# A change to a kernel

A Trainium2 kernel in raw Bass. Each change is traced through the code before it is run; then its result is given, and at the end why.

## The inputs

The reference program's inputs, by name, type and shape:

~~~text
x: float32 [2, 128, 256]
ctx_2048: float32 [2, 2048, 256]
L0_xattn_Wq: float32 [256, 256]
L0_xattn_bq: float32 [256]
L0_xattn_Wkv: float32 [256, 512]
L0_xattn_bkv: float32 [512]
L0_xattn_Wp: float32 [256, 256]
L0_xattn_bp: float32 [256]
L0_attn_qkv_w: float32 [768, 256]
L0_attn_q_norm_w: float32 [256]
L0_attn_k_norm_w: float32 [256]
L0_attn_qk_scale: float32 [256, 2]
L0_attn_qk_offset: float32 [256, 2]
L0_attn_lr_w: float32 [12, 256]
L0_attn_lr_b: float32 [12]
L0_attn_w0: float32 [4, 64, 64]
L0_attn_w1: float32 [4, 64, 64]
L0_attn_w2: float32 [4, 64, 64]
L0_attn_ttt_norm_w: float32 [64]
L0_attn_o_proj_w: float32 [256, 256]
L0_ffn_gate_w: float32 [704, 256]
L0_ffn_up_w: float32 [704, 256]
L0_ffn_down_w: float32 [256, 704]
L0_ffn_gate_s: float32 [704]
L0_ffn_up_s: float32 [704]
L0_ffn_down_s: float32 [256]
~~~

## The kernel

This version passes the check below. Parts that the changes do not touch are left out, as marked.

~~~python
from contextlib import ExitStack
import numpy as np
import concourse.bass as bass
from concourse import mybir
F32 = mybir.dt.float32
BF16 = mybir.dt.bfloat16
FP16 = mybir.dt.float16
I8 = mybir.dt.int8
ALU = mybir.AluOpType
ACT = mybir.ActivationFunctionType
AX = mybir.AxisListType
P = 128
B, S, C = 2, 128, 256
H, HD = 16, 16
KEYS = 2 * 2048
CHUNK = 64
TILES = 2
C2 = C // P
PARTS = 3
ROWS = 2 * PARTS * HD
PAIRS = H // 2
BLKS = KEYS // P
GRP = 4
NGRP = BLKS // GRP
KC = 1024
NKC = KEYS // KC
CB = KC // P
PER = 2 * TILES * NKC
NFW, FD = 4, 64
INTER = 704
IB = 6
LAG_V = 9
SLOTS = [k % 3 for k in range(PER - 1)] + [1]
USED = [next(d for d in range(1, PER) if SLOTS[(k - d) % PER] == SLOTS[k]) for k in range(PER)]
OFF = 1024.0
NEG = -1.0e30
LR_BIAS = float(np.log(np.expm1(0.001)))
ROW_SIZES = [("bkv", 2 * C), ("bq", C), ("bp", C)]
LATE_SIZES = [("qn_w", C), ("kn_w", C), ("qk_scale", 2 * C),
             ("qk_off", 2 * C), ("lr_b", 3 * NFW), ("ttt_w", C), ("down_s", C)]
ROW_AT = {}
# ... lines 42 to 45 left out
NROW = _at
# ... lines 47 to 50 left out
NLATE = _at
TAIL_SEMS = ("oT_ps oT x2_ps var2 rstd2 xn2 xT_ps xT qkv_ps vB_ps ss msq rqk vsb qk rope thf thv sqf ss64 r64 fqk fv "
# ... lines 53 to 55 left out
def perceiver_layer(nc, x, ctxT, Wq, Wkv, Wp, rows, ident, identh, qmask, Wqkv, Wo, W02, W1, W1T, Wgate, Wup,
                    Wdown, late_rows, cols, rope, causal, out):
    with ExitStack() as ctx:
        def sb(name, shape, dt=F32):
            return ctx.enter_context(nc.sbuf_tensor(name, shape, dt))
        def psum(name, shape, dt=F32):
            return ctx.enter_context(nc.psum_tensor(name, shape, dt))
        def sem(name):
            return ctx.enter_context(nc.semaphore(name))
        khatT = sb("khatT", [P, PAIRS, KEYS], BF16)
        work = sb("work", [P, 2, KEYS])
        half = GRP * C
        ctx_in = [work[:, 0, s * 1024:(s + 1) * 1024].rearrange("p (c t) -> p c t", c=C2) for s in range(2)]
        kf = [work[:, 0, 2048 + s * half:2048 + (s + 1) * half] for s in range(2)]
        khat = [work[:, 1, s * half:(s + 1) * half] for s in range(2)]
        krem = [work[:, 1, 2048 + s * half:2048 + (s + 1) * half] for s in range(2)]
        vf = sb("vf", [P, BLKS, C])
        vint = sb("vint", [P, BLKS, C], FP16)
        moff = sb("moff", [P, P], FP16)
        front = sb("front", [P, 2048])
        wkv = front[:, 0:C2 * 2 * C].rearrange("p (c n) -> p c n", c=C2)
        wq = front[:, 1024:1024 + C2 * C].rearrange("p (c n) -> p c n", c=C2)
        kint = front[:, 1536:2048].bitcast(I8).rearrange("p (s k) -> p s k", s=2)
        vsum = front[:].bitcast(FP16).rearrange("p (m c) -> p m c", c=C)
        packed = sb("packed", [P, 2, GRP, H, PARTS, HD], BF16)
        levT = sb("levT", [P, 4, CB, P], FP16)
        v8 = packed[:].rearrange("p s b h a d -> p (s b h a d)").bitcast(I8)[:, 0:BLKS * C].rearrange("p (b c) -> p b c", c=C)
        lev = packed[:].rearrange("p s b h a d -> p (s b h a d)").bitcast(FP16)[:, 0:4 * KC].rearrange("p (s k) -> p s k", s=4)
        wp = sb("wp", [P, C2, C])
        vec = sb("vec", [P, NROW])
        idf = sb("idf", [P, P])
        idb = sb("idb", [P, P], BF16)
        qm = sb("qm", [P, 2])
        xs = sb("xs", [P, TILES, C])
        xn = sb("xn", [P, TILES, C])
        xnT = sb("xnT", [P, C2, TILES * P])
        qf = sb("qf", [P, TILES, C])
        qi = sb("qi", [P, TILES * C], I8)
        qpk = sb("qpk", [P, TILES, H, PARTS, HD], BF16)
        qz = sb("qz", [P, PAIRS, 2, TILES * P], BF16)
        qfT = qf[:].rearrange("p t c -> p (t c)").rearrange("p (c t) -> p c t", c=C2)
        st = sb("st", [P, TILES, 6])
        mv = sb("mv", [P, TILES, 2])
        rstd = sb("rstd", [P, TILES])
        expo = sb("expo", [P, 16])
        kam = sb("kam", [P, 3, GRP * H])
        qam = sb("qam", [P, 3, TILES * H])
        vam = levT[:].rearrange("p s m q -> p (s m q)").bitcast(F32).rearrange("p (g c) -> p g c", g=NGRP)
        vmax = sb("vmax", [P, C])
        vcol = sb("vcol", [P, 2, C2])
        vbc = sb("vbc", [P, 2, C])
        smax = sb("smax", [P, 4, NKC])
        nbias = sb("nbias", [P, 4, NKC])
        ntop = sb("ntop", [P, 4])
        fac = sb("fac", [P, 4, NKC])
        fac255 = sb("fac255", [P, 4, NKC])
        esum = sb("esum", [P, 4, NKC])
        psums = sb("psums", [P, 4, NKC])
        den = sb("den", [P, 4, 2])
        oall = sb("oall", [P, TILES, C])
        lw = vf[:].rearrange("p b c -> p (b c)")
        keysm = khatT[:].rearrange("p j k -> p (j k)").bitcast(F32)
        exps = work[:].rearrange("p s k -> p (s k)")
        spare = vint[:].rearrange("p b c -> p (b c)").bitcast(F32)
        taken = {}
        def take(region, n):
            a = taken.get(id(region), 0)
            taken[id(region)] = a + n
            assert a + n <= region.shape[1], (a + n, region.shape)
            return region[:, a:a + n]
        NQ = 3 * C + 3 * NFW
# ... lines 127 to 158 left out
        PT = take(exps, 2 * H * P)
        kM = take(spare, 2 * 8 * B * S)
        hdn, bq_ = PT[:, 0:IB * 256], PT[:, 2048:2048 + IB * 256]
        small = sb("small", [P, 256])
        psS = psum("psS", [P, 3, KC])
        psT = psS[:, 2, :].rearrange("p (s k) -> p s k", s=2)
        psO = psum("psO", [P, 2, 512])
        kvps = [psS[:, s // 2, 512 * (s % 2):512 * (s % 2) + 512] for s in range(4)]
        x_in, w_in, id_in = sem("x_in"), sem("w_in"), sem("id_in")
        wkv_in, vec_in = sem("wkv_in"), sem("vec_in")
        ctx_sem = [sem("ctx_in0"), sem("ctx_in1")]
        kv_ps, kv_evac = sem("kv_ps"), sem("kv_evac")
        khat_ok, hi_ok, rem_ok, mid_ok, split_ok = (sem(n) for n in ("khat_ok", "hi_ok", "rem_ok", "mid_ok", "split_ok"))
        kT_ps, kT_evac = sem("kT_ps"), sem("kT_evac")
        dve_seq, pool_seq, act_seq = sem("dve_seq"), sem("pool_seq"), sem("act_seq")
        expo_ok, var_ok, rstd_ok, xn_ok = sem("expo_ok"), sem("var_ok"), sem("rstd_ok"), sem("xn_ok")
        xnT_ps, xnT_ok, q_ps, qpk_ok, qT_ps, qz_ok = (sem(n) for n in ("xnT_ps", "xnT_ok", "q_ps", "qpk_ok", "qT_ps", "qz_ok"))
        vmax_ok, vmaxT_ps, vcol_ok, vbc_ps, v8_ok, vint_ok = (sem(n) for n in ("vmax_ok", "vmaxT_ps", "vcol_ok", "vbc_ps", "v8_ok", "vint_ok"))
        s_ps, smax_ok, nbias_ok, exp_ok = sem("s_ps"), sem("smax_ok"), sem("nbias_ok"), sem("exp_ok")
        den_seq = sem("den_seq")
        ntop_ok, fac_ok, fac255_ok, lev_ok = sem("ntop_ok"), sem("fac_ok"), sem("fac255_ok"), sem("lev_ok")
        levT_in = [sem("levT_in%d" % n) for n in range(4)]
        pv_ps, o_ok, vsum_ok, moff_ok, sp_step = (sem(n) for n in ("pv_ps", "o_ok", "vsum_ok", "moff_ok", "sp_step"))
        oall_ok = sem("oall_ok")
        out_done = sem("out_done")
        act_step, pool_step = sem("act_step"), sem("pool_step")
        def row(name):
            a, b = ROW_AT[name]
            return vec[:, a:b]
        def over(ap, n):
            return ap.unsqueeze(2).to_broadcast([ap.shape[0], ap.shape[1], n])
        class Chain:
            def __init__(self, eng, s):
                self.eng, self.s, self.n, self.base = eng, s, 0, 0
            def __call__(self, ins):
                self.n += 1
                ins.then_inc(self.s, 1)
                self.eng.wait_ge(self.s, self.base + self.n)
            def loop(self, i, first, steps):
                self.start, self.steps, self.count = self.n, steps, None
                self.base = (i - first) * steps
            def leave(self, iterations):
                assert self.n - self.start == self.steps, (self.n - self.start)
                self.base, self.n = 0, self.start + self.steps * iterations
        def lrow(name):
            a, b = ROW_AT[name]
            return lvec[:, a:b]
        banks = [psS[:, s // 2, 512 * (s % 2):512 * (s % 2) + 512] for s in range(4)] + \
                [psT[:, 0, :], psT[:, 1, :], psO[:, 0, :], psO[:, 1, :]]
        late_w, late_v = sem("late_w"), sem("late_v")
        L = {n: sem("t_" + n) for n in TAIL_SEMS}
        block = ctx.enter_context(nc.Block())
        @block.sync
        def _(sp):
            sp.dma_start(wkv, Wkv.rearrange("(c p) n -> p c n", p=P)).then_inc(wkv_in, 16)
            def load(i, s):
                g = 2 * i + s
                sp.dma_start(ctx_in[s], ctxT.rearrange("(c p) (g t) -> g p c t", p=P, g=NGRP)[g]).then_inc(ctx_sem[s], 16)
# ... lines 217 to 237 left out
            def turn_levels(j, k):
                n = j * PER + k
                sp.wait_ge(lev_ok, n + 1)
                sp.sem_inc(sp_step, 1)
                if not (isinstance(j, int) and j == 0 and k < 4):
                    sp.wait_ge(pv_ps, n - 3)
                    sp.sem_inc(sp_step, 1)
                sp.dma_start_transpose(levT[:, k % 4, :, :], lev[:, k % 4, :]).then_inc(levT_in[k % 4], 16)
            for k in range(PER):
                turn_levels(0, k)
            with sp.Fori(1, PAIRS) as j:
                for k in range(PER):
                    turn_levels(j, k)
            sp.wait_ge(s_ps, 2 * PER)
            sp.dma_start(lvec, late_rows.to_broadcast([P, NLATE])).then_inc(late_v, 16)
            sp.dma_start(colv, cols).then_inc(late_v, 16)
# ... lines 254 to 261 left out
        def _(pe):
            def project(i, s):
                g = i * 2 + s
                pe.wait_ge(ctx_sem[s], (i + 1) * 16)
                for b in range(GRP):
                    if not (isinstance(i, int) and i == 0 and s == 0):
                        pe.wait_ge(kv_evac, (g - 1) * GRP + (b + 1))
                    for c in range(C2):
                        last = nc.tensor.matmul(kvps[b], ctx_in[s][:, c, b * P:(b + 1) * P], wkv[:, c, :],
                                                start=(c == 0), stop=(c == C2 - 1))
                    last.then_inc(kv_ps, 1)
            def turn_keys(g, s):
                pe.wait_ge(split_ok, g + 1)
                for b in range(GRP):
                    pe.wait_ge(kT_evac, g * GRP + b + 1)
                    bank = psT[0:ROWS, b % 2, :].bitcast(BF16)
                    for j in range(PAIRS):
                        last = nc.tensor.transpose(
                            bank[:, j * P:(j + 1) * P],
                            packed[:, s, b, 2 * j:2 * j + 2, :, :].rearrange("p h a d -> p (h a d)"), idb[:])
                    last.then_inc(kT_ps, 1)
# ... lines 283 to 323 left out
            def scores(j, k):
                n = j * PER + k
                sub, t, c = k // (TILES * NKC), k // NKC % TILES, k % NKC
                if not (isinstance(j, int) and j == 0 and k < 3):
                    pe.wait_ge(exp_ok, n - USED[k] + 1)
                for m in range(2):
                    last = nc.tensor.matmul(psS[:, SLOTS[k], m * 512:(m + 1) * 512],
                                            qz[0:ROWS, j, sub, t * P:(t + 1) * P],
                                            khatT[0:ROWS, j, c * KC + m * 512:c * KC + (m + 1) * 512],
                                            start=True, stop=True)
                last.then_inc(s_ps, 1)
            def values(j, k):
                sub, tile, c = k // (TILES * NKC), k // NKC, k % NKC
                pe.wait_ge(levT_in[k % 4], (j * (PER // 4) + k // 4 + 1) * 16)
                if c == 0 and not (isinstance(j, int) and j == 0 and tile < 2):
                    pe.wait_ge(o_ok, j * (2 * TILES) + tile - 1)
                if isinstance(j, int) and j == 0 and k == 0:
                    pe.wait_ge(vint_ok, NGRP)
# ... lines 342 to 351 left out
                last.then_inc(pv_ps, 1)
            def pair(j, first):
                for k in range(PER):
                    scores(j, k)
                    if k >= LAG_V:
                        values(j, k - LAG_V)
                    elif not first:
                        values(j - 1, k - LAG_V + PER)
# ... lines 360 to 364 left out
            def turn4(dst, src, done):
                for t in range(TILES):
                    for c in range(C2):
                        last = nc.tensor.transpose(dst[:, c * 256 + t * P:c * 256 + (t + 1) * P], src(t, c), idf[:])
                last.then_inc(done, 1)
            def dense(dst, srcT, w, done):
                for t in range(TILES):
                    for c in range(C2):
                        last = nc.tensor.matmul(dst[:, t * C:(t + 1) * C], srcT[:, c, t * P:(t + 1) * P], w[:, c, :],
                                                start=(c == 0), stop=(c == C2 - 1))
                last.then_inc(done, 1)
# ... lines 376 to 433 left out
            def self_scores(t):
                keys = (t + 1) * CHUNK
                for q4 in range(4):
                    for b in range(B):
                        dst = (banks[q4] if t == 1 else banks[q4 // 2][:, (q4 % 2) * 256:(q4 % 2) * 256 + 256])
                        last = nc.tensor.matmul(dst[b * CHUNK:(b + 1) * CHUNK, :],
                                                qaT[:, q4 // 2, t * P + b * CHUNK:t * P + (b + 1) * CHUNK],
                                                kMv[:, q4 // 2, (q4 % 2) * 4:(q4 % 2) * 4 + 4, b, 0:keys],
                                                start=True, stop=True)
                last.then_inc(L["score_ps"], 1)
# ... lines 444 to 527 left out
        def _(dve):
# ... lines 529 to 535 left out
            link(last)
            nc.vector.tensor_scalar(rstd[:], mv[:, :, 1], 1e-5, None, ALU.add).then_inc(var_ok, 1)
            dve.wait_ge(rstd_ok, 1)
            for t in range(TILES):
# ... lines 540 to 543 left out
            def keys(i, s):
                g = i * 2 + s
                for b in range(GRP):
                    dve.wait_ge(kv_ps, g * GRP + b + 1)
                    if b == 0 and not (isinstance(i, int) and i == 0):
                        dve.wait_ge(rem_ok, g - 1)
                    nc.vector.tensor_tensor(kf[s][:, b * C:(b + 1) * C], kvps[b][:, 0:C], row("bkv")[:, 0:C], ALU.add)
                    nc.vector.tensor_tensor(vf[:, bass.ds(g * GRP + b, 1), :], kvps[b][:, C:2 * C].unsqueeze(1),
                                            row("bkv")[:, C:2 * C].unsqueeze(1), ALU.add).then_inc(kv_evac, 1)
                dve.wait_ge(kv_evac, (g + 1) * GRP)
                link(nc.vector.tensor_reduce(kam[:, 0, :], kf[s].rearrange("p (m d) -> p m d", d=HD), AX.X, ALU.max,
                                             apply_absolute_value=True))
                link(nc.vector.tensor_scalar(kam[:, 1, :], kam[:, 0, :], 1.0 / 127.0, 1e-8, ALU.mult, ALU.max))
                link(nc.vector.reciprocal(kam[:, 2, :], kam[:, 1, :]))
                link(nc.vector.tensor_tensor(kint[:, s, :].rearrange("p (m d) -> p m d", d=HD),
                                             kf[s].rearrange("p (m d) -> p m d", d=HD), over(kam[:, 2, :], HD), ALU.mult))
                nc.vector.tensor_tensor(khat[s].rearrange("p (m d) -> p m d", d=HD),
                                        kint[:, s, :].rearrange("p (m d) -> p m d", d=HD),
                                        over(kam[:, 1, :], HD), ALU.mult).then_inc(khat_ok, 1)
                link(nc.vector.tensor_reduce(vam[:, bass.ds(g, 1), :].rearrange("p o f -> p (o f)"), vf[:, bass.ds(g * GRP, GRP), :].rearrange("p b f -> p f b"),
                                             AX.X, ALU.max, apply_absolute_value=True))
            keys(0, 0)
            keys(0, 1)
            dve.wait_ge(q_ps, 1)
            link(nc.vector.tensor_tensor(qf[:], psO[:, 1, :].rearrange("p (t c) -> p t c", t=TILES),
                                         row("bq").unsqueeze(1).to_broadcast([P, TILES, C]), ALU.add))
            qv = qf[:].rearrange("p t (h d) -> p (t h) d", d=HD)
            link(nc.vector.tensor_scalar(qf[:], qf[:], HD ** -0.5, None, ALU.mult))
            link(nc.vector.tensor_reduce(qam[:, 0, :], qv, AX.X, ALU.max, apply_absolute_value=True))
            link(nc.vector.tensor_scalar(qam[:, 1, :], qam[:, 0, :], 1.0 / 127.0, 1e-8, ALU.mult, ALU.max))
            link(nc.vector.reciprocal(qam[:, 2, :], qam[:, 1, :]))
            link(nc.vector.tensor_tensor(qi[:].rearrange("p (m d) -> p m d", d=HD), qv, over(qam[:, 2, :], HD), ALU.mult))
            for a in range(PARTS):
                last = nc.vector.tensor_copy(qpk[:, :, :, a, :].rearrange("p t h d -> p (t h) d"),
                                             qi[:].rearrange("p (m d) -> p m d", d=HD))
            last.then_inc(qpk_ok, 1)
            nc.vector.tensor_tensor(xs[:], xs[:], row("bp").unsqueeze(1).to_broadcast([P, TILES, C]), ALU.add)
            with dve.Fori(1, NGRP // 2) as i:
                link.loop(i, 1, 2 * 5)
                keys(i, 0)
                keys(i, 1)
            link.leave(NGRP // 2 - 1)
            nc.vector.tensor_reduce(vmax[:], vam[:].rearrange("p g f -> p f g"), AX.X, ALU.max).then_inc(vmax_ok, 1)
            dve.wait_ge(vmaxT_ps, 1)
            link(nc.vector.tensor_reduce(vcol[:, 0, :], psO[:, 0, 0:C].rearrange("p (c t) -> p c t", c=C2), AX.X, ALU.max))
            link(nc.vector.tensor_scalar(vcol[:, 0, :], vcol[:, 0, :], 1.0 / 127.0, 1e-8, ALU.mult, ALU.max))
            nc.vector.reciprocal(vcol[:, 1, :], vcol[:, 0, :]).then_inc(vcol_ok, 1)
            dve.wait_ge(vbc_ps, 1)
            link(nc.vector.tensor_copy(vbc[:], psO[:, 1, :].rearrange("p (k c) -> p k c", k=2)))
            def score_max(j, k):
                n = j * PER + k
                sub, t, c = k // (TILES * NKC), k // NKC % TILES, k % NKC
                dve.wait_ge(s_ps, n + 1)
                nc.vector.tensor_reduce(smax[:, k // NKC, c:c + 1], psS[:, SLOTS[k], :], AX.X, ALU.max).then_inc(smax_ok, 1)
                dve.wait_ge(smax_ok, n + 1)
                h = j * 2 + sub
                nc.vector.tensor_scalar(nbias[:, k // NKC, c:c + 1], smax[:, k // NKC, c:c + 1],
                                        qam[:, 1, bass.ds(h + t * H, 1)], -1.0, ALU.mult, ALU.mult).then_inc(nbias_ok, 1)
                if c == NKC - 1:
                    dve.wait_ge(nbias_ok, n + 1)
                    nc.vector.tensor_reduce(ntop[:, k // NKC:k // NKC + 1], nbias[:, k // NKC, :], AX.X,
                                            ALU.min).then_inc(ntop_ok, 1)
            def factors(j, tile):
                T = j * (2 * TILES) + tile
                dve.wait_ge(fac_ok, T + 1)
                nc.vector.tensor_scalar(fac255[:, tile, :], fac[:, tile, :], 255.0, None, ALU.mult).then_inc(fac255_ok, 1)
                dve.wait_ge(fac255_ok, T + 1)
                nc.vector.tensor_tensor(psums[:, tile, :], fac255[:, tile, :], esum[:, tile, :], ALU.mult).then_inc(den_seq, 1)
                dve.wait_ge(den_seq, T * 3 + 1)
                nc.vector.tensor_reduce(den[:, tile, 0:1], psums[:, tile, :], AX.X, ALU.add).then_inc(den_seq, 1)
                dve.wait_ge(den_seq, T * 3 + 2)
                nc.vector.reciprocal(den[:, tile, 1:2], den[:, tile, 0:1]).then_inc(den_seq, 1)
            def normalise(j, tile):
                T = j * (2 * TILES) + tile
                sub, t = tile // TILES, tile % TILES
                dve.wait_ge(pv_ps, (T + 1) * NKC)
                dve.wait_ge(den_seq, T * 3 + 3)
                nc.vector.tensor_scalar(oall[:, t, bass.ds(j * 2 * HD + sub * HD, HD)], psO[:, tile % 2, 0:HD],
                                        den[:, tile, 1:2], None, ALU.mult).then_inc(o_ok, 1)
            LAG_N = LAG_V + NKC
            def pair(j, first):
                for k in range(PER):
                    score_max(j, k)
                    if first and k < NGRP:
                        nc.vector.tensor_tensor(v8[:, k * GRP:(k + 1) * GRP, :], vf[:, k * GRP:(k + 1) * GRP, :],
                                                vbc[:, 1:2, :].to_broadcast([P, GRP, C]), ALU.mult).then_inc(v8_ok, 1)
                    if k % NKC == 0:
                        if k >= NKC:
                            factors(j, k // NKC - 1)
                        elif not first:
                            factors(j - 1, 2 * TILES - 1)
                    if k % NKC == LAG_N % NKC:
                        if k >= LAG_N:
                            normalise(j, (k - LAG_N) // NKC)
                        elif not first:
                            normalise(j - 1, (k - LAG_N + PER) // NKC)
            dve.wait_ge(kT_ps, BLKS)
            pair(0, True)
            with dve.Fori(1, PAIRS) as j:
                pair(j, False)
            factors(PAIRS - 1, 2 * TILES - 1)
            for k in range(PER, PER + LAG_V + 1):
                if k % NKC == LAG_N % NKC:
                    normalise(PAIRS - 1, (k - LAG_N) // NKC)
            dve.wait_ge(o_ok, H * TILES)
            nc.vector.tensor_tensor(oall[:], oall[:], vbc[:, 0:1, :].to_broadcast([P, TILES, C]), ALU.mult).then_inc(oall_ok, 1)
            TT, TS, STT = nc.vector.tensor_tensor, nc.vector.tensor_scalar, nc.vector.scalar_tensor_tensor
            def norm(n):
                for t in range(TILES):
                    last = nc.vector.bn_stats(st[:, t, :], xs[:, t, :])
                link(last)
                for t in range(TILES):
                    last = nc.vector.bn_aggr(mv[:, t, :], st[:, t, :])
                link(last)
                TS(rstd[:], mv[:, :, 1], 1e-5, None, ALU.add).then_inc(L["var%d" % n], 1)
                dve.wait_ge(L["rstd%d" % n], 1)
                for t in range(TILES):
                    last = TS(xn[:, t, :], xs[:, t, :], mv[:, t, 0:1], rstd[:, t:t + 1], ALU.subtract, ALU.mult)
                last.then_inc(L["xn%d" % n], 1)
# ... lines 663 to 669 left out
            link(TS(msq, msq, 1.0 / C, 1e-6, ALU.mult, ALU.add))
            dve.sem_inc(L["msq"], 1)
            dve.wait_ge(L["rqk"], 1)
            for t in range(TILES):
# ... lines 674 to 681 left out
            link(TT(ft, ft, per_tile(lrow("qk_off")), ALU.add))
            dve.sem_inc(L["thf"], 1)
            dve.wait_ge(L["thv"], 1)
            link(STT(fv, thv, 1.0, vT0, ALU.add, ALU.mult))
            TS(fv, fv, 0.5, None, ALU.mult).then_inc(L["fv"], 1)
            z, az, sp_ = small[:, 56:68], small[:, 68:80], small[:, 80:92]
            link(TT(z, banks[4][:, C:NQ - 2 * C], lrow("lr_b"), ALU.add))
            link(TS(z, z, LR_BIAS, None, ALU.add))
            link(TS(az, z, -1.0, None, ALU.mult))
            link(TT(az, az, z, ALU.max))
            dve.sem_inc(L["ls1"], 1)
            dve.wait_ge(L["thf"], 2)
            link(STT(f, th, 1.0, f, ALU.add, ALU.mult))
            dve.sem_inc(L["sqf"], 1)
            dve.wait_ge(L["sqf"], 2)
            link(nc.vector.tensor_reduce(r64, th.rearrange("p (m d) -> p m d", d=FD), AX.X, ALU.add))
            link(TS(r64, r64, 4e-12, None, ALU.add))
            dve.sem_inc(L["ss64"], 1)
            dve.wait_ge(L["r64"], 1)
            fm = f.rearrange("p (m d) -> p m d", d=FD)
# ... lines 702 to 704 left out
            for m in range(0, 8, 2):
                for half in range(2):
                    last = TS(kMv[:, half, m].rearrange("p b t c -> p t b c"),
                              banks[1][:, half * 256:(half + 1) * 256].rearrange("p (t b c) -> p t b c", t=TILES, b=B),
                              colv[:, 2 * IB + m:2 * IB + m + 1], None, ALU.mult)
                last.then_inc(L["kM"], 1)
            dve.wait_ge(L["fT_ps"], 1)
            link(nc.vector.tensor_copy(fT[:, 0:4, :].rearrange("p w t -> p (w t)"), banks[2]))
            nc.vector.tensor_copy(fT[:, 4:8, :].rearrange("p w t -> p (w t)"), banks[3]).then_inc(L["fT"], 1)
            dve.wait_ge(L["ls3"], 1)
            link(TS(z, z, 0.0, None, ALU.max))
            link(TT(z, z, sp_, ALU.add))
            lr = z.rearrange("p (k h) -> p k h", k=3)
# ... lines 718 to 736 left out
            def shift(t):
                keys = (t + 1) * CHUNK
                e = (exs[:, 1024:3072] if t == 1 else exs[:, 0:1024]).rearrange("p (h s) -> p h s", h=H)
                ps = psS[:].rearrange("p a k -> p (a k)")[:, 0:H * keys].rearrange("p (h s) -> p h s", h=H)
                mask = caus[:, P - keys:P].unsqueeze(1).to_broadcast([P, H, keys])
                mx = small[:, 96 + t * H:96 + (t + 1) * H]
                link(STT(e, ps, HD ** -0.5, mask, ALU.mult, ALU.add))
                dve.sem_inc(L["shifted"], 1)
                link(nc.vector.tensor_reduce(mx, e, AX.X, ALU.max))
                TT(e, e, over(mx, keys), ALU.subtract).then_inc(L["ls4"], 1)
# ... lines 747 to 763 left out
            for n, t in enumerate((1, 0)):
                dve.wait_ge(L["exps"], n + 1)
                e = (exs[:, 1024:3072] if t == 1 else exs[:, 0:1024]).rearrange("p (h s) -> p h s", h=H)
                link(nc.vector.tensor_reduce(sums[:, t * H:(t + 1) * H], e, AX.X, ALU.add))
            link(nc.vector.reciprocal(sums, sums))
            orr = small[:, 128:136]
            dve.wait_ge(L["osq"], 1)
            link(nc.vector.tensor_reduce(orr, osq.rearrange("p (m d) -> p m d", d=FD), AX.X, ALU.add))
            link(TS(orr, orr, 1.0 / FD, 1e-6, ALU.mult, ALU.add))
            dve.sem_inc(L["oss"], 1)
            dve.wait_ge(L["orr"], 1)
            om = ott.rearrange("p (m d) -> p m d", d=FD)
# ... lines 776 to 801 left out
        def _(act):
            def hi_mid(g, s):
                act.wait_ge(khat_ok, g + 1)
                if not (isinstance(g, int) and g < 2):
                    act.wait_ge(kT_ps, (g - 1) * GRP)
                part = lambda a: packed[:, s, :, :, a, :].rearrange("p b h d -> p (b h) d")
                nc.scalar.activation(part(0), khat[s].rearrange("p (m d) -> p m d", d=HD), ACT.Copy).then_inc(hi_ok, 1)
                act.wait_ge(rem_ok, g + 1)
                nc.scalar.activation(part(1), krem[s].rearrange("p (m d) -> p m d", d=HD), ACT.Copy).then_inc(mid_ok, 1)
            def keep_keys(g):
                for b in range(GRP):
                    act.wait_ge(kT_ps, g * GRP + b + 1)
                    act.sem_inc(act_step, 1)
                    nc.scalar.activation(khatT[0:ROWS, :, bass.ds(g * (GRP * P) + b * P, P)],
                                         psT[0:ROWS, b % 2, :].bitcast(BF16).rearrange("p (j t) -> p j t", j=PAIRS),
                                         ACT.Copy).then_inc(kT_evac, 1)
            hi_mid(0, 0)
# ... lines 819 to 822 left out
            for t in range(TILES):
                for sub in range(2):
                    last = nc.scalar.activation(qz[0:ROWS, :, sub, t * P:(t + 1) * P],
                                                psT[0:ROWS, t, :].bitcast(BF16).rearrange("p (j q) -> p j q", j=PAIRS),
                                                ACT.Copy, scale=qm[0:ROWS, sub:sub + 1])
                last.then_inc(kT_evac, 1)
            with act.Fori(1, NGRP // 2) as i:
                for s in range(2):
                    keep_keys(i * 2 + s - 2)
                    hi_mid(i * 2 + s, s)
            for g in range(NGRP - 2, NGRP):
                keep_keys(g)
            def exponentials(j, k):
                n = j * PER + k
                sub, t, c = k // (TILES * NKC), k // NKC % TILES, k % NKC
                tile = k // NKC
                act.wait_ge(nbias_ok, n + 1)
                if not (isinstance(j, int) and j == 0 and k < 2 * NKC):
                    act.wait_ge(lev_ok, n - 2 * NKC + 1)
                act.sem_inc(act_step, 1)
                nc.scalar.activation(work[:, tile % 2, c * KC:(c + 1) * KC], psS[:, SLOTS[k], :], ACT.Exp,
                                     bias=nbias[:, tile, c:c + 1],
                                     scale=qam[:, 1, bass.ds(j * 2 + sub + t * H, 1)],
                                     accum_out=esum[:, tile, c:c + 1]).then_inc(exp_ok, 1)
                if c == NKC - 1:
                    act.wait_ge(ntop_ok, j * (2 * TILES) + tile + 1)
                    nc.scalar.activation(fac[:, tile, :], nbias[:, tile, :], ACT.Exp, bias=ntop[:, tile:tile + 1],
                                         scale=-1.0).then_inc(fac_ok, 1)
            def pair(j, first):
                for k in range(PER):
                    exponentials(j, k)
                    if first and k < NGRP:
                        act.wait_ge(v8_ok, k + 1)
                        nc.scalar.activation(vint[:, k * GRP:(k + 1) * GRP, :], v8[:, k * GRP:(k + 1) * GRP, :],
                                             ACT.Copy).then_inc(vint_ok, 1)
            pair(0, True)
            with act.Fori(1, PAIRS) as j:
                pair(j, False)
            A = nc.scalar.activation
            chain = Chain(act, act_seq)
            flat = lambda ap: ap.rearrange("p c t -> p (c t)")
            act.wait_ge(L["oT_ps"], 1)
            A(flat(qfT), banks[0], ACT.Copy).then_inc(L["oT"], 1)
            act.wait_ge(L["xT_ps"], 1)
            A(flat(xnT[:]), banks[0], ACT.Copy).then_inc(L["xT"], 1)
            act.wait_ge(L["qkv_ps"], 1)
            for t in range(TILES):
                for w in range(2):
                    A(th[:, (t * 2 + w) * 256:(t * 2 + w + 1) * 256], banks[2 + t][:, w * 256:(w + 1) * 256], ACT.Square,
                      accum_out=small[:, t * 2 + w:t * 2 + w + 1]).then_inc(L["ss"], 1)
            act.wait_ge(L["qkv_ps"], 2)
            A(vT0, banks[4][:, 0:C], ACT.Copy).then_inc(L["vsb"], 1)
            A(thv, banks[4][:, 0:C], ACT.Tanh, scale=0.5).then_inc(L["thv"], 1)
            act.wait_ge(L["vB_ps"], 1)
            A(vB.rearrange("p b c -> p (b c)"), banks[6], ACT.Copy).then_inc(L["vBs"], 1)
            act.wait_ge(L["ss"], 4)
            act.wait_ge(L["thf"], 1)
            A(th, f, ACT.Tanh, scale=0.5).then_inc(L["thf"], 1)
            act.wait_ge(L["sqf"], 1)
            A(th, f, ACT.Square).then_inc(L["sqf"], 1)
            act.wait_ge(L["ls1"], 1)
            chain(A(small[:, 68:80], small[:, 68:80], ACT.Exp, scale=-1.0))
            A(small[:, 80:92], small[:, 68:80], ACT.Ln, bias=1.0).then_inc(L["ls3"], 1)
            act.wait_ge(L["qkT_ps"], 1)
            A(qaT.rearrange("p f t -> p (f t)"), banks[0], ACT.Copy).then_inc(L["qaT"], 1)
            kMv = kM.rearrange("p (f m b t c) -> p f m b t c", f=2, m=8, b=B, t=TILES)
            act.wait_ge(L["kM"], 4)
            for m in range(1, 8, 2):
                for half in range(2):
                    last = A(kMv[:, half, m].rearrange("p b t c -> p t b c"),
                             banks[1][:, half * 256:(half + 1) * 256].rearrange("p (t b c) -> p t b c", t=TILES, b=B),
                             ACT.Copy, scale=colv[:, 2 * IB + m:2 * IB + m + 1])
                last.then_inc(L["kM"], 1)
            byp = lambda ap: ap.rearrange("p (j a e) -> p a j e", j=2, a=2)
            act.wait_ge(L["g_ps"], 1)
            A(byp(t1), psT[:, :, 0:256].rearrange("p a (j k) -> p a j k", j=2)[:, :, :, 0:FD], ACT.Tanh,
              scale=0.5).then_inc(L["tg"], 1)
            A(byp(dsb), psT[:, :, 256:384].rearrange("p a (j e) -> p a j e", j=2), ACT.Copy).then_inc(L["dsb"], 1)
            for t in range(TILES):
                act.wait_ge(*((L["g_ps"], 2) if t == 0 else (L["q1_ps"], 1)))
                if t == 1:
                    act.wait_ge(L["ls4"], 1)
                    A(exs[:, 1024:3072], exs[:, 1024:3072], ACT.Exp).then_inc(L["exps"], 1)
                A(byp(thq[:, t * C:(t + 1) * C]),
                  psO[:, :, t * 256:(t + 1) * 256].rearrange("p a (j k) -> p a j k", j=2)[:, :, :, 0:FD], ACT.Tanh,
                  scale=0.5).then_inc(L["tq"], 1)
            act.wait_ge(L["ls4"], 2)
            A(exs[:, 0:1024], exs[:, 0:1024], ACT.Exp).then_inc(L["exps"], 1)
            act.wait_ge(L["hqT_ps"], 1)
            A(hqT.rearrange("p t j k -> p (t j k)"), banks[2], ACT.Copy).then_inc(L["hqT"], 1)
# ... lines 913 to 926 left out
            hs = small[:, 136:142]
            chain(A(hs, colv[:, 0:IB], ACT.Copy, scale=0.5))
            act.wait_ge(L["bq"], 1)
            act.wait_ge(L["x3T_ps"], 1)
            A(flat(xnT[:]), banks[0], ACT.Copy).then_inc(L["x3T"], 1)
            for k in range(IB):
                act.wait_ge(L["gu_ps"], k + 1)
                A(bq_[:, k * 256:(k + 1) * 256], banks[1 + k][:, 256:512], ACT.Copy, scale=small[:, 142 + k:143 + k])
                A(hdn[:, k * 256:(k + 1) * 256], banks[1 + k][:, 0:256], ACT.Tanh, scale=hs[:, k:k + 1]).then_inc(L["thg"], 1)
        @block.gpsimd
        def _(pool):
            nc.gpsimd.memset(expo[:], -0.5).then_inc(expo_ok, 1)
            pool.wait_ge(expo_ok, 1)
            pool.wait_ge(var_ok, 1)
            nc.gpsimd.tensor_tensor(rstd[:], rstd[:], expo[:, 0:TILES], ALU.pow).then_inc(rstd_ok, 1)
            def remainders(g, s):
                v = lambda ap: ap.rearrange("p (m d) -> p m d", d=HD)
                part = lambda a: packed[:, s, :, :, a, :].rearrange("p b h d -> p (b h) d")
                pool.wait_ge(hi_ok, g + 1)
                if not (isinstance(g, int) and g < 2):
                    pool.wait_ge(split_ok, g - 1)
                nc.gpsimd.tensor_tensor(v(krem[s]), v(khat[s]), part(0), ALU.subtract).then_inc(rem_ok, 1)
                pool.wait_ge(mid_ok, g + 1)
                nc.gpsimd.tensor_tensor(part(2), v(krem[s]), part(1), ALU.subtract).then_inc(split_ok, 1)
            for g in range(2):
                remainders(g, g)
            with pool.Fori(1, NGRP // 2) as i:
                for s in range(2):
                    remainders(i * 2 + s, s)
            nc.gpsimd.memset(moff[:], -OFF).then_inc(moff_ok, 1)
            for g in range(NGRP):
                pool.wait_ge(vint_ok, g + 1)
                two = vint[:, g * GRP:(g + 1) * GRP, :].rearrange("p (m two) c -> p two m c", two=2)
                nc.gpsimd.tensor_tensor(vsum[:, g * (GRP // 2):(g + 1) * (GRP // 2), :], two[:, 0], two[:, 1],
                                        ALU.add).then_inc(vsum_ok, 1)
            pool.wait_ge(vsum_ok, NGRP)
            pool.wait_ge(vint_ok, NGRP)
            def pair(j, first):
                for k in range(PER):
                    n = j * PER + k
                    tile, c = k // NKC, k % NKC
                    if c == 0:
                        pool.wait_ge(fac255_ok, j * (2 * TILES) + tile + 1)
                    if not (first and k < 4):
                        pool.wait_ge(levT_in[k % 4], (j * (PER // 4) + k // 4) * 16)
                    pool.sem_inc(pool_step, 1)
                    nc.gpsimd.tensor_scalar(lev[:, k % 4, :], work[:, tile % 2, c * KC:(c + 1) * KC],
                                            fac255[:, tile, c:c + 1], OFF, ALU.mult, ALU.add).then_inc(lev_ok, 1)
            pair(0, True)
            with pool.Fori(1, PAIRS) as j:
                pair(j, False)
            G = nc.gpsimd.tensor_tensor
            pow_ = ALU.pow
            chain = Chain(pool, pool_seq)
            pool.wait_ge(L["var2"], 1)
            G(rstd[:], rstd[:], expo[:, 0:TILES], pow_).then_inc(L["rstd2"], 1)
            pool.wait_ge(L["msq"], 1)
            G(small[:, 0:4], small[:, 0:4], expo[:, 0:4], pow_).then_inc(L["rqk"], 1)
            pool.wait_ge(L["qk"], 1)
            v = lambda ap: ap.rearrange("p (t m d) -> p t m d", t=TILES, d=HD)
            x1, x2 = v(qk)[:, :, :, 0:8], v(qk)[:, :, :, 8:16]
# ... lines 988 to 994 left out
            G(v(qkr)[:, :, :, 8:16], a, b_, ALU.add).then_inc(L["rope"], 1)
            pool.wait_ge(L["ss64"], 1)
            G(small[:, 8:24], small[:, 8:24], expo[:, 0:16], pow_).then_inc(L["r64"], 1)
            pool.wait_ge(L["oss"], 1)
            G(small[:, 128:136], small[:, 128:136], expo[:, 0:8], pow_).then_inc(L["orr"], 1)
            chain(G(small[:, 142:148], colv[:, 0:IB], colv[:, IB:2 * IB], ALU.mult))
            nc.gpsimd.tensor_scalar(small[:, 142:148], small[:, 142:148], 0.5, 0.0, ALU.mult, ALU.add).then_inc(L["bq"], 1)
            pool.wait_ge(L["var3"], 1)
            G(rstd[:], rstd[:], expo[:, 0:TILES], pow_).then_inc(L["rstd3"], 1)
def kernel(**inputs):
# ... lines 1005 to 1008 left out
    rows = np.concatenate([
        i["L0_xattn_bkv"], i["L0_xattn_bq"], i["L0_xattn_bp"]])[None]
    late_rows = np.concatenate([i[pre + "q_norm_w"], i[pre + "k_norm_w"],
        i[pre + "qk_scale"].T.ravel(), i[pre + "qk_offset"].T.ravel(), i[pre + "lr_b"],
        np.tile(i[pre + "ttt_norm_w"], NFW), i["L0_ffn_down_s"]])[None]
# ... lines 1014 to 1023 left out
    freq = 1.0 / np.float32(500000.0) ** (np.arange(HD // 2, dtype=np.float32) / np.float32(HD // 2))
    angle = np.arange(S, dtype=np.float32)[:, None] * freq[None, :].astype(np.float32)
    rope = np.stack([np.cos(angle), np.sin(angle)]).astype(np.float32)
    rope = np.tile(rope.reshape(2, TILES, CHUNK, HD // 2).transpose(2, 0, 1, 3), (B, 1, 1, 1))
    own = np.where(np.arange(CHUNK)[:, None] >= np.arange(CHUNK)[None, :], 0.0, NEG).astype(np.float32)
    causal = np.tile(np.concatenate([np.zeros_like(own), own], axis=1), (B, 1))
    arrays = {
# ... lines 1031 to 1044 left out
    args = {n: nc.dram_tensor("in_" + n, a.shape, mybir.dt.from_np(a.dtype), kind="ExternalInput").ap()
            for n, a in arrays.items()}
    args["out"] = nc.dram_tensor("out_0", (B, S, C), F32, kind="ExternalOutput").ap()
# ... lines 1048 to 1051 left out
~~~

## The check

Each version is built for the chip and then run in the instruction-level simulator with its race detector on. The run must end, and the outputs must be finite and agree with the reference within bounds. A version can fail by a data race, a semaphore race, a deadlock, NaN or inf, wrong values, a read of memory that it has not written, or a refusal by the build. The simulator fills memory that was never written with NaN and refuses most reads of bytes that still belong to an earlier tile.

## Change 1, to the kernel above

~~~diff
--- before.py
+++ after.py
@@ -81,6 +81,7 @@
         levT = sb("levT", [P, 4, CB, P], FP16)
         v8 = packed[:].rearrange("p s b h a d -> p (s b h a d)").bitcast(I8)[:, 0:BLKS * C].rearrange("p (b c) -> p b c", c=C)
         lev = packed[:].rearrange("p s b h a d -> p (s b h a d)").bitcast(FP16)[:, 0:4 * KC].rearrange("p (s k) -> p s k", s=4)
+        unused = packed[:].rearrange("p s b h a d -> p (s b h a d)")[:, 4 * KC:5 * KC]
         wp = sb("wp", [P, C2, C])
         vec = sb("vec", [P, NROW])
         idf = sb("idf", [P, P])
@@ -104,7 +105,6 @@
         vmax = sb("vmax", [P, C])
         vcol = sb("vcol", [P, 2, C2])
         vbc = sb("vbc", [P, 2, C])
-        smax = sb("smax", [P, 4, NKC])
         nbias = sb("nbias", [P, 4, NKC])
         ntop = sb("ntop", [P, 4])
         fac = sb("fac", [P, 4, NKC])
@@ -174,8 +174,8 @@
         expo_ok, var_ok, rstd_ok, xn_ok = sem("expo_ok"), sem("var_ok"), sem("rstd_ok"), sem("xn_ok")
         xnT_ps, xnT_ok, q_ps, qpk_ok, qT_ps, qz_ok = (sem(n) for n in ("xnT_ps", "xnT_ok", "q_ps", "qpk_ok", "qT_ps", "qz_ok"))
         vmax_ok, vmaxT_ps, vcol_ok, vbc_ps, v8_ok, vint_ok = (sem(n) for n in ("vmax_ok", "vmaxT_ps", "vcol_ok", "vbc_ps", "v8_ok", "vint_ok"))
-        s_ps, smax_ok, nbias_ok, exp_ok = sem("s_ps"), sem("smax_ok"), sem("nbias_ok"), sem("exp_ok")
-        den_seq = sem("den_seq")
+        s_ps, nbias_ok, exp_ok = sem("s_ps"), sem("nbias_ok"), sem("exp_ok")
+        den_ok, inv_ok, dve_step = sem("den_ok"), sem("inv_ok"), sem("dve_step")
         ntop_ok, fac_ok, fac255_ok, lev_ok = sem("ntop_ok"), sem("fac_ok"), sem("fac255_ok"), sem("lev_ok")
         levT_in = [sem("levT_in%d" % n) for n in range(4)]
         pv_ps, o_ok, vsum_ok, moff_ok, sp_step = (sem(n) for n in ("pv_ps", "o_ok", "vsum_ok", "moff_ok", "sp_step"))
@@ -573,6 +573,7 @@
             link(nc.vector.tensor_scalar(qam[:, 1, :], qam[:, 0, :], 1.0 / 127.0, 1e-8, ALU.mult, ALU.max))
             link(nc.vector.reciprocal(qam[:, 2, :], qam[:, 1, :]))
             link(nc.vector.tensor_tensor(qi[:].rearrange("p (m d) -> p m d", d=HD), qv, over(qam[:, 2, :], HD), ALU.mult))
+            nc.vector.tensor_scalar(qam[:, 0, :], qam[:, 1, :], -1.0, None, ALU.mult)
             for a in range(PARTS):
                 last = nc.vector.tensor_copy(qpk[:, :, :, a, :].rearrange("p t h d -> p (t h) d"),
                                              qi[:].rearrange("p (m d) -> p m d", d=HD))
@@ -594,30 +595,24 @@
                 n = j * PER + k
                 sub, t, c = k // (TILES * NKC), k // NKC % TILES, k % NKC
                 dve.wait_ge(s_ps, n + 1)
-                nc.vector.tensor_reduce(smax[:, k // NKC, c:c + 1], psS[:, SLOTS[k], :], AX.X, ALU.max).then_inc(smax_ok, 1)
-                dve.wait_ge(smax_ok, n + 1)
-                h = j * 2 + sub
-                nc.vector.tensor_scalar(nbias[:, k // NKC, c:c + 1], smax[:, k // NKC, c:c + 1],
-                                        qam[:, 1, bass.ds(h + t * H, 1)], -1.0, ALU.mult, ALU.mult).then_inc(nbias_ok, 1)
-                if c == NKC - 1:
-                    dve.wait_ge(nbias_ok, n + 1)
-                    nc.vector.tensor_reduce(ntop[:, k // NKC:k // NKC + 1], nbias[:, k // NKC, :], AX.X,
-                                            ALU.min).then_inc(ntop_ok, 1)
-            def factors(j, tile):
-                T = j * (2 * TILES) + tile
-                dve.wait_ge(fac_ok, T + 1)
-                nc.vector.tensor_scalar(fac255[:, tile, :], fac[:, tile, :], 255.0, None, ALU.mult).then_inc(fac255_ok, 1)
-                dve.wait_ge(fac255_ok, T + 1)
-                nc.vector.tensor_tensor(psums[:, tile, :], fac255[:, tile, :], esum[:, tile, :], ALU.mult).then_inc(den_seq, 1)
-                dve.wait_ge(den_seq, T * 3 + 1)
-                nc.vector.tensor_reduce(den[:, tile, 0:1], psums[:, tile, :], AX.X, ALU.add).then_inc(den_seq, 1)
-                dve.wait_ge(den_seq, T * 3 + 2)
-                nc.vector.reciprocal(den[:, tile, 1:2], den[:, tile, 0:1]).then_inc(den_seq, 1)
+                dve.sem_inc(dve_step, 1)
+                nc.vector.tensor_scalar(unused, psS[:, SLOTS[k], :], qam[:, 0, bass.ds(j * 2 + sub + t * H, 1)], None,
+                                        ALU.mult, ALU.min, accum_out=nbias[:, k // NKC, c:c + 1]).then_inc(nbias_ok, 1)
+            def top(j, tile):
+                dve.wait_ge(nbias_ok, j * PER + (tile + 1) * NKC)
+                nc.vector.tensor_reduce(ntop[:, tile:tile + 1], nbias[:, tile, :], AX.X, ALU.min).then_inc(ntop_ok, 1)
+            def row_sum(j, tile):
+                dve.wait_ge(fac_ok, j * (2 * TILES) + tile + 1)
+                nc.vector.scalar_tensor_tensor(psums[:, tile, :], fac[:, tile, :], 255.0, esum[:, tile, :], ALU.mult,
+                                               ALU.mult, accum_out=den[:, tile, 0:1]).then_inc(den_ok, 1)
+            def inverse(j, tile):
+                dve.wait_ge(den_ok, j * (2 * TILES) + tile + 1)
+                nc.vector.reciprocal(den[:, tile, 1:2], den[:, tile, 0:1]).then_inc(inv_ok, 1)
             def normalise(j, tile):
                 T = j * (2 * TILES) + tile
                 sub, t = tile // TILES, tile % TILES
                 dve.wait_ge(pv_ps, (T + 1) * NKC)
-                dve.wait_ge(den_seq, T * 3 + 3)
+                dve.wait_ge(inv_ok, T + 1)
                 nc.vector.tensor_scalar(oall[:, t, bass.ds(j * 2 * HD + sub * HD, HD)], psO[:, tile % 2, 0:HD],
                                         den[:, tile, 1:2], None, ALU.mult).then_inc(o_ok, 1)
             LAG_N = LAG_V + NKC
@@ -627,11 +622,11 @@
                     if first and k < NGRP:
                         nc.vector.tensor_tensor(v8[:, k * GRP:(k + 1) * GRP, :], vf[:, k * GRP:(k + 1) * GRP, :],
                                                 vbc[:, 1:2, :].to_broadcast([P, GRP, C]), ALU.mult).then_inc(v8_ok, 1)
-                    if k % NKC == 0:
-                        if k >= NKC:
-                            factors(j, k // NKC - 1)
-                        elif not first:
-                            factors(j - 1, 2 * TILES - 1)
+                    step = {0: top, 2: row_sum, 3: inverse}.get(k % NKC)
+                    if step and k >= NKC:
+                        step(j, k // NKC - 1)
+                    elif step and not first:
+                        step(j - 1, 2 * TILES - 1)
                     if k % NKC == LAG_N % NKC:
                         if k >= LAG_N:
                             normalise(j, (k - LAG_N) // NKC)
@@ -641,7 +636,9 @@
             pair(0, True)
             with dve.Fori(1, PAIRS) as j:
                 pair(j, False)
-            factors(PAIRS - 1, 2 * TILES - 1)
+            top(PAIRS - 1, 2 * TILES - 1)
+            row_sum(PAIRS - 1, 2 * TILES - 1)
+            inverse(PAIRS - 1, 2 * TILES - 1)
             for k in range(PER, PER + LAG_V + 1):
                 if k % NKC == LAG_N % NKC:
                     normalise(PAIRS - 1, (k - LAG_N) // NKC)
@@ -844,13 +841,17 @@
                                      bias=nbias[:, tile, c:c + 1],
                                      scale=qam[:, 1, bass.ds(j * 2 + sub + t * H, 1)],
                                      accum_out=esum[:, tile, c:c + 1]).then_inc(exp_ok, 1)
-                if c == NKC - 1:
-                    act.wait_ge(ntop_ok, j * (2 * TILES) + tile + 1)
-                    nc.scalar.activation(fac[:, tile, :], nbias[:, tile, :], ACT.Exp, bias=ntop[:, tile:tile + 1],
-                                         scale=-1.0).then_inc(fac_ok, 1)
+            def factors(j, tile):
+                act.wait_ge(ntop_ok, j * (2 * TILES) + tile + 1)
+                nc.scalar.activation(fac[:, tile, :], nbias[:, tile, :], ACT.Exp, bias=ntop[:, tile:tile + 1],
+                                     scale=-1.0).then_inc(fac_ok, 1)
             def pair(j, first):
                 for k in range(PER):
                     exponentials(j, k)
+                    if k % NKC == 0 and k >= NKC:
+                        factors(j, k // NKC - 1)
+                    elif k % NKC == 0 and not first:
+                        factors(j - 1, 2 * TILES - 1)
                     if first and k < NGRP:
                         act.wait_ge(v8_ok, k + 1)
                         nc.scalar.activation(vint[:, k * GRP:(k + 1) * GRP, :], v8[:, k * GRP:(k + 1) * GRP, :],
@@ -858,6 +859,7 @@
             pair(0, True)
             with act.Fori(1, PAIRS) as j:
                 pair(j, False)
+            factors(PAIRS - 1, 2 * TILES - 1)
             A = nc.scalar.activation
             chain = Chain(act, act_seq)
             flat = lambda ap: ap.rearrange("p c t -> p (c t)")
@@ -966,7 +968,11 @@
                     n = j * PER + k
                     tile, c = k // NKC, k % NKC
                     if c == 0:
-                        pool.wait_ge(fac255_ok, j * (2 * TILES) + tile + 1)
+                        T = j * (2 * TILES) + tile
+                        pool.wait_ge(fac_ok, T + 1)
+                        nc.gpsimd.tensor_scalar(fac255[:, tile, :], fac[:, tile, :], 255.0, 1.0, ALU.mult,
+                                                ALU.mult).then_inc(fac255_ok, 1)
+                        pool.wait_ge(fac255_ok, T + 1)
                     if not (first and k < 4):
                         pool.wait_ge(levT_in[k % 4], (j * (PER // 4) + k // 4) * 16)
                     pool.sem_inc(pool_step, 1)
~~~

### Trace

1. Hunks in order.
 - `unused`: alias of `packed`, bf16 elements 4096 to 5119.
 - `smax` dropped. Semaphores `smax_ok`, `den_seq` go; `den_ok`, `inv_ok`, `dve_step` come.
 - `qam[:, 0, :]` is rewritten as minus `qam[:, 1, :]`.
 - `score_max`: one `tensor_scalar` from `psS[:, SLOTS[k], :]` with `accum_out=nbias`.
 - `top`, `row_sum`, `inverse` replace the vector `factors`, at k % 4 = 0, 2, 3; `normalise` waits on `inv_ok`.
 - Vector tail: three calls in place of one.
 - Scalar engine: `factors` moves one score step later, plus one call after the loop.
 - Pool: writes `fac255` itself after `fac_ok`.

2. Bytes of `unused`. `packed` holds 2*4*16*3*16 = 6144 bf16 elements, 12288 bytes. `v8` takes 32*256 = 8192 bytes from 0. `lev` takes 4*1024 fp16, also 8192 bytes from 0. `unused` takes bytes 8192 to 10239, inside `packed` and clear of both. The [P, 1024] shape matches `psS[:, SLOTS[k], :]`.

3. Can key splitting still use those bytes? PE transposes read `packed` after `split_ok`, and `split_ok` follows the Scalar writes through `hi_ok` and `mid_ok`. The vector queue has `dve.wait_ge(kT_ps, BLKS)`, 32, before `pair(0, True)`. All 8 groups times 4 blocks of transposes are then finished, so the first `unused` write is ordered after every older access.

4. Each `score_max` overwrites `unused` with no self-wait since the previous one. Is this an unordered pair? Both writes are by VectorE, which the Trainium skill (TensorE page) gives as strict FIFO, and the vector page says the next op starts after the pipe drains, except where an op is not held. Its warning about DRAIN concerns a read after a write. Nothing reads `unused`, so stale data has no consumer. Two writes of a single engine stay in order; how strictly the detector treats them is a residual doubt.

5. `qam[:, 0, :]`. Its old value, the absolute maximum, is read by the `qam[:, 1, :]` computation, which is linked. The new write reads `qam[:, 1, :]`, already linked. It carries no link itself; its reader is `score_max(0, 0)`. Between them stand several later vector instructions whose completion is waited for, for example the links in `keys(i, 0)` and the link on `vbc`. On a FIFO engine those cover it. The Scalar engine reads only row 1.

6. Value of `nbias`. Old: max(s) * q * -1. New: min over s * (-q). q is at least 1e-8, so multiplication by -q reverses order, and both give -q * max(s). The index `j * 2 + sub + t * H` equals the old `h + t * H`. The operation pair is `ALU.mult, ALU.min` with `None` for the second scalar, so min serves as the accumulator's reduction. Could the bf16 output spoil it? `accum_out` is an fp32 tensor, separate from the main output. A small bias change would in any case enter both the exponentials and `fac`, so it would largely cancel. The Trainium skill does not say how this accumulator is seeded; seeding by 0 would only lower the bias to at most 0.

7. Vector self-dependencies. `top(j, tile)` waits `nbias_ok >= 16j + 4(tile+1)`. First trip: k = 4, value 4, and `score_max(0, 4)` has already been issued. For j = 1, k = 0 it is `top(0, 3)`, value 16. Last: `top(7, 3)`, value 128. `row_sum` runs at k = 6 on `fac_ok >= 1`, `inverse` at k = 7 on `den_ok >= 1`, `normalise(0, 0)` at k = 13 on `inv_ok >= 1`. In the tail `inverse(7, 3)` raises `inv_ok` to 32; k = 17, 21, 25 normalise tiles 1, 2, 3. `o_ok` reaches 32 = H * TILES.

8. `row_sum` reads `fac` and `esum`. `fac_ok` T+1 comes from a Scalar instruction queued after all four exponentials of the tile, so both are complete. The product is fac * 255 * esum, as before. The accumulation wants addition while both named operations are mult; the call's name and destination show intent for a sum. The Trainium skill does not say which reduction this form uses, so it stays a small doubt. All operands are SBUF fp32 and the form is vector.

9. Reuse across j.
 - `nbias[:, 0]` at j = 1, k = 0: `row_sum(0, 0)` waited for `fac_ok`, hence the old `factors` read is past. For tile 3, rewritten at k = 12, `row_sum(j-1, 3)` at k = 2 did the same.
 - `ntop`: `top(j, tile)` follows `row_sum(j-1, tile)` and its `fac_ok` wait.
 - `fac`: Scalar `factors(j, tile)` waits for `ntop_ok` from an instruction behind `row_sum(j-1, tile)`. Pool's read preceded the `lev_ok` increments that exponentials wait for: at n they need `lev_ok >= n - 7`, well past the previous j's tile.
 - `esum[:, 3]`: rewritten at k = 12 after `nbias_ok`, behind `row_sum(j-1, 3)` at k = 2.
 - `den`: `normalise(j-1, 3)` is at k = 9 of j, while `row_sum(j, 3)` and `inverse(j, 3)` are at k = 2 and 3 of j + 1.

10. Pool. `fac255` tile is written, `fac255_ok` waited to T+1, then used as a scalar. That wait satisfies the cross-core warning of the GPSIMD page. Previous readers of the tile are 13 or more steps back and covered by the `levT_in` waits, which follow `lev_ok`. The operands are SBUF, with two scalars like the other Pool calls. The vector engine no longer reads `fac255`.

11. Does the delayed `factors` close a cycle? Tile 0's `fac` follows exponential 4, which needs score 4 and no `lev`. Exponential 8 needs `lev_ok >= 1`; lev 0 needs `fac_ok` 1, already queued before it, and `vint_ok` 8, queued at k = 7. Exponential 12 needs lev 4, which needs tile 1's `fac`, queued after exponential 8. In the first pair the vector queue at k = 4 does `score_max`, `v8` chunk 4, then `top`; Scalar does exponential 4, waits `ntop_ok`, then `v8_ok` 5. Both are available.

12. PE: values(0) comes after scores(9). It needs lev 0, hence exponential 4. Scores(9) needs exponential 6 or so, no lev. Values(8) at j = 1, k = 1 waits `o_ok >= 1`, from k = 13. `normalise(0, 0)` needs `pv_ps` 4, values(3) after scores(12). Middle trip: values 16j needs exponential 16j + 4, whose scores precede scores 16j + 9. At the end, `factors(7, 3)` waits `ntop_ok` 32 and feeds `fac_ok` 32, which Pool and `row_sum` await. No cycle.

13. PSUM: the vector engine reads slot SLOTS[k] after `s_ps`; the exponential reads it after `nbias_ok`; PE rewrites after `exp_ok`. No new bank pair. `dve_step` is never waited for, like `act_step`. Semaphores grow by one.

14. Names: no printed line still uses `smax`, `smax_ok` or `den_seq`. Lines left out cannot be judged. SBUF shrinks.

15. Forecast: no ordering, aliasing or cycle fault is shown. The riskiest new access is the repeated `unused` write, closed against the key phase by `dve.wait_ge(kT_ps, BLKS)` and among itself by the vector FIFO. The remaining doubts are the accumulator forms in the builder. A pass is expected.

Verdict before the run: it passes the check (chance of passing: 77 in 100).

### Result

The version failed with a data race.

~~~text
RaceCondition: Single-core race (core 0)
WRITE(packed) without proper synchronization with prior op WRITE(packed) which is DVE instruction #136, but this WRITE is only synchronized with DVE instructions through #135.
Prior Instruction I-2705 : DVE TensorScalarPtr out=[dt.bfloat16@packed_set+4096:[[6144, 128], [1, 1024]], dt.float32@nbias_set:[[16, 128], [1, 1]]] in=[dt.float32@psS_set:[[3072, 128], [1, 1024]], dt.float32@qam_set:[[96, 128], [1, 1]]] op0=AluOpType.mult reverse0=False op1=AluOpType.min reverse1=False apply_transpose=False is_tensor_scalar_addr=False is_scalar_tensor_tensor=False is_tensor_tensor_scan=False negate_second_output=False  update:S[nbias_ok]++1
Current Instruction I-2709 : DVE TensorScalarPtr out=[dt.bfloat16@packed_set+4096:[[6144, 128], [1, 1024]], dt.float32@nbias_set+1:[[16, 128], [1, 1]]] in=[dt.float32@psS_set+1024:[[3072, 128], [1, 1024]], dt.float32@qam_set:[[96, 128], [1, 1]]] op0=AluOpType.mult reverse0=False op1=AluOpType.min reverse1=False apply_transpose=False is_tensor_scalar_addr=False is_scalar_tensor_tensor=False is_tensor_tensor_scan=False negate_second_output=False  update:S[nbias_ok]++1
~~~

## Why change 1 failed

Another version passed the same check. Against the failing version:

~~~diff
--- before.py
+++ after.py
@@ -81,7 +81,7 @@
         levT = sb("levT", [P, 4, CB, P], FP16)
         v8 = packed[:].rearrange("p s b h a d -> p (s b h a d)").bitcast(I8)[:, 0:BLKS * C].rearrange("p (b c) -> p b c", c=C)
         lev = packed[:].rearrange("p s b h a d -> p (s b h a d)").bitcast(FP16)[:, 0:4 * KC].rearrange("p (s k) -> p s k", s=4)
-        unused = packed[:].rearrange("p s b h a d -> p (s b h a d)")[:, 4 * KC:5 * KC]
+        unused = packed[:].rearrange("p s b h a d -> p (s b h a d)")[:, 4 * KC:6 * KC]
         wp = sb("wp", [P, C2, C])
         vec = sb("vec", [P, NROW])
         idf = sb("idf", [P, P])
@@ -595,8 +595,10 @@
                 n = j * PER + k
                 sub, t, c = k // (TILES * NKC), k // NKC % TILES, k % NKC
                 dve.wait_ge(s_ps, n + 1)
+                if not (isinstance(j, int) and j == 0 and k < 2):
+                    dve.wait_ge(nbias_ok, n - 1)
                 dve.sem_inc(dve_step, 1)
-                nc.vector.tensor_scalar(unused, psS[:, SLOTS[k], :], qam[:, 0, bass.ds(j * 2 + sub + t * H, 1)], None,
+                nc.vector.tensor_scalar(unused[:, k % 2 * KC:(k % 2 + 1) * KC], psS[:, SLOTS[k], :], qam[:, 0, bass.ds(j * 2 + sub + t * H, 1)], None,
                                         ALU.mult, ALU.min, accum_out=nbias[:, k // NKC, c:c + 1]).then_inc(nbias_ok, 1)
             def top(j, tile):
                 dve.wait_ge(nbias_ok, j * PER + (tile + 1) * NKC)
~~~

Every `score_max` call writes its full [P, 1024] product to the same scratch, `unused = packed[...][:, 4 * KC:5 * KC]`. Before that write the vector queue waits only on `dve.wait_ge(s_ps, n + 1)`, which counts PE work. Nothing waits for the previous call's `nbias_ok`. The message names two successive calls: I-2705 (`nbias_set`, `psS_set` at offset 0, k = 0) and I-2709 (`nbias_set+1`, `psS_set+1024`, k = 1), both on `packed_set+4096`. The second is synchronized with DVE instructions only through #135, while the first is #136. The rule is drawn from the message: an overwrite by VectorE of what an earlier VectorE instruction wrote needs a wait or an explicit drain, and queue order does not count.

The repair doubles `unused` to `4 * KC:6 * KC`, alternates halves with `k % 2`, and waits `nbias_ok >= n - 1`, which covers call n - 2, the last writer of that half. PER = 16 is even, so the parity holds across j. That orders every overlapping pair, a real cure.

On a chip the bytes are never read, and bf16 elements 4096 to 6143 of `packed` lie clear of `lev` and `v8`. Whichever write lands last, no result changes, so only the checker objects.

The trace in hindsight. Step 4 reached the exact pair and dismissed it: "Two writes of a single engine stay in order". It assumed that FIFO issue and the drain satisfy the detector, left "how strictly the detector treats them" as a doubt, and step 15 then listed the access as closed "among itself by the vector FIFO". The printed code showed otherwise: `link` and the semaphore waits stand between dependent vector instructions throughout, and the `tensor_scalar` has `then_inc(nbias_ok, 1)` that no line of the vector queue waits for before k = 1. The only waits of `score_max` there are on `s_ps`, and the first `top` comes at k = 4.

Step 5 is sound, and differs from step 4: what covers the `qam[:, 0, :]` write is a later vector completion that is waited for, as the step says. Step 12 is also right: values(8) runs at j = 1, k = 1, and its tile 2 needs `o_ok >= 1`, met at vector k = 13.

To carry over. When a change adds a throwaway output that successive VectorE instructions overwrite, look before each rewrite for a wait that covers the previous writer (on its own semaphore or on a later vector completion) or an explicit drain; that nothing reads the bytes, and that the queue is FIFO, does not satisfy the race detector.
